# A change to a kernel

A Trainium2 kernel in Tile for eight cores. Each change is traced through the code before it is run; then its result is given, and at the end why.

## The reference

~~~python
import numpy as np
import jax
import jax.numpy as jnp
def _softmax(x, axis=-1):
    return jax.nn.softmax(x, axis=axis)
def _gelu(x):
    return jax.nn.gelu(x, approximate=True)
def _silu(x):
    return jax.nn.silu(x)
def _sigmoid(x):
    return jax.nn.sigmoid(x)
def _layernorm(x, axis=-1, eps=1e-05):
    m = jnp.mean(x, axis=axis, keepdims=True)
    v = jnp.var(x, axis=axis, keepdims=True)
    return (x - m) / jnp.sqrt(v + eps)
def _scatter_add(tgt, idx, src, axis=0):
    return tgt.at[idx].add(src)
def _segment_sum(src, seg, n):
    return jax.ops.segment_sum(src, seg, n)
kernel_name = 'mk_flamingo_gated_d1_seqx_r8_fe298c'
def setup_float32(seed: int=0):
    np.random.seed(seed)
    _w = jnp.asarray
    def _rec_inputs():
        import jax
        import jax.numpy as jnp
        _rk = jax.random.key(0)
        x = -0.0003929 + 0.9999 * jax.random.normal(jax.random.fold_in(_rk, 1), (32, 56, 256), jnp.float32)
        _lenS = 56 - jax.random.randint(jax.random.fold_in(_rk, 7), (32,), 0, max(1, 56 // 4) + 1, jnp.int32)
        _lenS2 = 1500 - jax.random.randint(jax.random.fold_in(_rk, 8), (32,), 0, max(1, 1500 // 4) + 1, jnp.int32)
        _ctx_2048P = jax.random.normal(jax.random.fold_in(_rk, 11), (32, 16, 256), jnp.float32)
        _ctx_2048c = jax.random.dirichlet(jax.random.fold_in(_rk, 511), 0.3 * jnp.ones((16,), jnp.float32), (32, 1500))
        _ctx_2048t = jnp.einsum('bsk,bkd->bsd', _ctx_2048c, _ctx_2048P)
        _ctx_2048t = _ctx_2048t * jax.lax.rsqrt(jnp.mean(jnp.square(_ctx_2048t)) + 1e-12) * 0.953939
        ctx_2048 = -0.000514642 + 1.00011 * (_ctx_2048t + 0.3 * jax.random.normal(jax.random.fold_in(_rk, 611), (32, 1500, 256), jnp.float32))
        _g = jax.random.normal(jax.random.fold_in(_rk, 9001), (2, 1), jnp.float32)
        _g = jnp.sign(_g) * jnp.maximum(jnp.abs(_g), 1.0) + (_g == 0) * 1.0
        g_xattn = _g[0]
        g_ffn = _g[1]
        return (x, ctx_2048, g_xattn, g_ffn)
    x, ctx_2048, g_xattn, g_ffn = _rec_inputs()
    def _L0_xattn_setup():
        import jax, jax.numpy as jnp
        import numpy as np
        DIM = 256
        NHEADS = 32
        HEAD_DIM = DIM // NHEADS
        EPS = 1e-06
        def _rmsnorm(t):
            return t * jax.lax.rsqrt(jnp.mean(t * t, axis=-1, keepdims=True) + EPS)
        key = jax.random.key(0)
        kx, kc, kq, kk, kv = jax.random.split(key, 5)
        x = jax.random.normal(kx, (2, 512, DIM), dtype=jnp.float32)
        context = jax.random.normal(kc, (2, 64, DIM), dtype=jnp.float32)
        std = 0.02
        Wq = jax.random.normal(kq, (DIM, DIM), dtype=jnp.float32) * std
        Wk = jax.random.normal(kk, (DIM, DIM), dtype=jnp.float32) * std
        Wv = jax.random.normal(kv, (DIM, DIM), dtype=jnp.float32) * std
        return {'x': x, 'context': context, 'Wq': Wq, 'Wk': Wk, 'Wv': Wv}
    _L0_xattn_all = _L0_xattn_setup()
    _L0_xattn_in = {k: v for k, v in _L0_xattn_all.items() if k in ('Wq', 'Wk', 'Wv')}
    del _L0_xattn_all
    def _L0_ffn_setup():
        import jax, jax.numpy as jnp
        import numpy as np
        import math
        N_EMBD = 256
        N_HEAD = 16
        HEAD_DIM = N_EMBD // N_HEAD
        B, T = (2, 256)
        key = jax.random.key(0)
        k1, k2, k3 = jax.random.split(key, 3)
        x = jax.random.normal(k1, (B, T, N_EMBD), dtype=jnp.float32)
        W_gate = jax.random.normal(k2, (N_HEAD, N_EMBD), dtype=jnp.float32) * 0.02
        W_qkv = jax.random.normal(k3, (3 * N_EMBD, N_EMBD), dtype=jnp.float32) * 0.02
        return {'x': x, 'W_gate': W_gate, 'W_qkv': W_qkv}
    _L0_ffn_all = _L0_ffn_setup()
    _L0_ffn_in = {k: v for k, v in _L0_ffn_all.items() if k in ('W_gate', 'W_qkv')}
    del _L0_ffn_all
    return {'x': x, 'ctx_2048': ctx_2048, 'g_xattn': g_xattn, 'g_ffn': g_ffn, 'L0_xattn_Wq': _L0_xattn_in['Wq'], 'L0_xattn_Wk': _L0_xattn_in['Wk'], 'L0_xattn_Wv': _L0_xattn_in['Wv'], 'L0_ffn_W_gate': _L0_ffn_in['W_gate'], 'L0_ffn_W_qkv': _L0_ffn_in['W_qkv']}
def reference_float32(x, ctx_2048, g_xattn, g_ffn, L0_xattn_Wq, L0_xattn_Wk, L0_xattn_Wv, L0_ffn_W_gate, L0_ffn_W_qkv):
    import jax
    import jax.numpy as jnp
    def _L0_xattn_ref(x, context, Wq, Wk, Wv):
        import jax, jax.numpy as jnp
        import numpy as np
        DIM = 256
        NHEADS = 32
        HEAD_DIM = DIM // NHEADS
        EPS = 1e-06
        def _rmsnorm(t):
            return t * jax.lax.rsqrt(jnp.mean(t * t, axis=-1, keepdims=True) + EPS)
        b, n, _ = x.shape
        m = context.shape[1]
        q = x @ Wq.T
        k_raw = context @ Wk.T
        v_raw = context @ Wv.T
        q = q.reshape(b, n, NHEADS, HEAD_DIM).transpose(0, 2, 1, 3)
        kv = jnp.concatenate([k_raw, v_raw], axis=-1)
        kv = kv.reshape(b, m, NHEADS, HEAD_DIM, 2)
        k = kv[..., 0].transpose(0, 2, 1, 3)
        v = kv[..., 1].transpose(0, 2, 1, 3)
        q = _rmsnorm(q)
        k = _rmsnorm(k)
        scale = HEAD_DIM ** (-0.5)
        scores = jnp.einsum('bhnd,bhmd->bhnm', q, k) * scale
        attn = jax.nn.softmax(scores, axis=-1)
        out = jnp.einsum('bhnm,bhmd->bhnd', attn, v)
        return out.transpose(0, 2, 1, 3).reshape(b, n, NHEADS * HEAD_DIM)
    def _L0_ffn_ref(x, W_gate, W_qkv):
        import jax, jax.numpy as jnp
        import numpy as np
        import math
        N_EMBD = 256
        N_HEAD = 16
        HEAD_DIM = N_EMBD // N_HEAD
        B, T = (2, 256)
        Bb, Tt, C = x.shape
        H, hd = (N_HEAD, HEAD_DIM)
        gating = jax.nn.softmax(x @ W_gate.T, axis=-1)
        idx = jnp.argmax(gating, axis=-1)
        indicator = jax.nn.one_hot(idx, H, dtype=gating.dtype)
        top1_val = jnp.max(gating, axis=-1, keepdims=True)
        gating_top1 = indicator * top1_val
        qkv = x @ W_qkv.T
        q, k, v = jnp.split(qkv, 3, axis=-1)
        k = k.reshape(Bb, Tt, H, hd)
        v = v.reshape(Bb, Tt, H, hd)
        k_shared = jnp.einsum('bth,bthd->btd', indicator, k)
        v_shared = jnp.einsum('bth,bthd->btd', gating_top1, v)
        q = q.reshape(Bb, Tt, H, hd).transpose(0, 2, 1, 3)
        att = jnp.einsum('bhqd,bkd->bhqk', q, k_shared) * (1.0 / math.sqrt(hd))
        causal = jnp.tril(jnp.ones((Tt, Tt), dtype=bool))
        att = jnp.where(causal[None, None, :, :], att, -jnp.inf)
        att = jax.nn.softmax(att, axis=-1)
        y = jnp.einsum('bhqk,bkd->bhqd', att, v_shared)
        y = y.transpose(0, 2, 1, 3).reshape(Bb, Tt, C)
        return y
    x = x + jnp.tanh(g_xattn[0]) * _L0_xattn_ref(_layernorm(x, axis=-1), ctx_2048, L0_xattn_Wq, L0_xattn_Wk, L0_xattn_Wv)
    x = x + jnp.tanh(g_ffn[0]) * _L0_ffn_ref(_layernorm(x, axis=-1), L0_ffn_W_gate, L0_ffn_W_qkv)
    return x
_drawn_inputs = setup_float32
def setup_float32(seed=0):
    import zlib
    import numpy as np
    out = dict(_drawn_inputs(seed))
    spreads = {}
    factors = {'L0_ffn_W_gate': 3.874, 'L0_ffn_W_qkv': 3.272}
    for name, (base, spread) in spreads.items():
        noise = np.random.default_rng([zlib.crc32(name.encode()), seed]).standard_normal(out[name].shape)
        drawn = base * np.exp(spread * noise) if base else spread * noise
        out[name] = jnp.asarray(drawn.astype(out[name].dtype))
    for name, factor in factors.items():
        out[name] = (out[name] * factor).astype(out[name].dtype)
    return out
def setup_inputs():
    return {k: jnp.asarray(v).astype(jnp.bfloat16) for k, v in setup_float32(0).items()}
def reference(**inputs):
    out = reference_float32(**{k: v.astype(jnp.float32) for k, v in inputs.items()})
    return jax.tree.map(lambda v: v.astype(jnp.bfloat16), out)
~~~

## The kernel

This version passes the check below. Lines that stand in the diff are not repeated here, as marked.

~~~python
import concourse.bass as bass
import concourse.tile as tile
from concourse import mybir
BF = mybir.dt.bfloat16
F32 = mybir.dt.float32
U32 = mybir.dt.uint32
ACTF = mybir.ActivationFunctionType
ALU = mybir.AluOpType
AX = mybir.AxisListType
ENG = mybir.EngineType
NB = 4
NT = 56
# ... lines 13 to 21 stand in the diff
    ax = ("core_a", "core_b", "hbm")
    return {"x": (ax, None, None), "ctx_2048": (ax, None, None)}
def kernel(tc, ins, outs):
    with tc.manual_schedule(engines={ENG.PE, ENG.Activation, ENG.DVE, ENG.Pool}):
        body(tc, ins, outs)
def body(tc, ins, outs):
    nc = tc.nc
    x, ctx = ins["x"], ins["ctx_2048"]
    out = outs[0]
    Wq, Wk, Wv = ins["L0_xattn_Wq"], ins["L0_xattn_Wk"], ins["L0_xattn_Wv"]
    Wg, Wqkv = ins["L0_ffn_W_gate"], ins["L0_ffn_W_qkv"]
    with (
        tc.sbuf_pool(name="const", bufs=1) as cp,
        tc.sbuf_pool(name="work", bufs=2) as wp,
        tc.psum_pool(name="ps_s", bufs=3) as psS,
        tc.psum_pool(name="ps_x", bufs=1) as psX,
# ... lines 38 to 83 stand in the diff
        P = [cp.tile([128, 32, 64], BF, name=f"P{i}") for i in range(NP)]
        for t in P:
            nc.gpsimd.memset(t[:, :, NT:64], 0.0)
        nc.gpsimd.memset(kT[:, :, :, CT:128], 0.0)
        bm4 = cp.tile([128, 2, 2], BF, name="bm4")
        bm16 = cp.tile([128, 8], BF, name="bm16")
        with nc.allow_low_precision(reason="exact 0/1 masks"):
            nc.vector.tensor_reduce(bm4[:], ident[:].rearrange("p (j g d i) -> p g i j d", j=4, g=2, i=2), AX.XY, ALU.add)
            nc.vector.tensor_reduce(bm16[:], ident[:].rearrange("p (a d) -> p a d", a=8), AX.X, ALU.add)
        qbd = [cp.tile([128, 2, 4, NT], BF, name=f"qbd{b}") for b in range(NB)]
        att = [cp.tile([128, 32, 8], F32, name=f"att{p}") for p in range(2)]
        acc = [cp.tile([128, 16, 17], F32, name=f"acc{b}") for b in range(NB)]
        def X(shape, dt, nm):
# ... lines 97 to 130 stand in the diff
            nc.vector.bn_aggr(mv[:], st[:])
            rstd = wp.tile([128, 1], F32, name="rstd" + tag)
# ... lines 133 to 195 stand in the diff
            nc.gpsimd.tensor_tensor(t2[:], t1[:, :, 0:2], t1[:, :, 2:4], ALU.add)
# ... lines 197 to 219 stand in the diff
            pr = [psS.tile([128, 2, 512], F32, name="s", tag="s") for _ in range(2)]
            pairs[c] = pr
            for h in range(2):
                for j in range(4):
                    sl = slice(32 * j, 32 * j + 32)
                    nc.tensor.matmul(pr[j // 2][:, j % 2, 224 * h:224 * h + 224], kT[sl, h, c],
                                     qbd[b][sl, h].rearrange("p a n -> p (a n)"), start=(h == 0), stop=True,
                                     skip_group_check=True)
        def st_E(c, t):
            Pt = P[c % NP]
# ... lines 230 to 240 stand in the diff
                        for g2 in range(2):
# ... lines 242 to 248 stand in the diff
                nc.vector.tensor_copy(acc[b][:], ps[:])
            else:
                nc.vector.tensor_tensor(acc[b][:], ps[:], acc[b][:], ALU.add)
        def finish(b):
            p, b2 = b // 2, b % 2
            rec = wp.tile([128, 16], F32, name="rec")
            nc.vector.reciprocal(rec[:], acc[b][:, :, 16])
            av = att[p][:].rearrange("p (g two) d -> p g two d", two=2)
            for o in range(2):
                nc.vector.tensor_tensor(
                    av[64 * b2:64 * b2 + NT, :, o, :], acc[b][64 * o:64 * o + NT, :, 8 * o:8 * o + 8],
                    rec[64 * o:64 * o + NT].unsqueeze(2).to_broadcast([NT, 16, 8]), ALU.mult)
        tg = cp.tile([128, 2], F32, name="tg")
        cmask = cp.tile([128, 8, NT], BF, name="cmask")
        iota16 = cp.tile([128, 16], F32, name="iota16")
        ebuf = cp.tile([128, 16, 64], BF, name="ebuf")
        vbd = [cp.tile([128, 2, 17], BF, name=f"vbd{b2}") for b2 in range(2)]
        w2T = cp.tile([128, 2, 6, 128], BF, name="w2T")
        wgT = cp.tile([128, 2, 16], BF, name="wgT")
        def ffn_consts():
            ng = cp.tile([128, 2], F32, name="ng")
            nc.vector.tensor_scalar(ng[:], gx[:], -1.0, None, ALU.mult)
            ga = cp.tile([128, 2], F32, name="ga")
            nc.vector.tensor_tensor(ga[:], gx[:], ng[:], ALU.max)
            ge = cp.tile([128, 2], F32, name="ge")
            nc.scalar.activation(ge[:], ga[:], ACTF.Exp, scale=-2.0)
            gn = cp.tile([128, 2], F32, name="gn")
            nc.vector.tensor_scalar(gn[:], ge[:], -1.0, 1.0, ALU.mult, ALU.add)
            gs = cp.tile([128, 2], F32, name="gs")
            nc.vector.tensor_scalar(gs[:], gx[:], 0.0, 2.0, ALU.is_ge, ALU.mult)
            nc.vector.tensor_scalar(gs[:], gs[:], -1.0, None, ALU.add)
            nc.vector.tensor_tensor(gn[:], gn[:], gs[:], ALU.mult)
            gd = cp.tile([128, 2], F32, name="gd")
            nc.vector.tensor_scalar(gd[:], ge[:], 1.0, None, ALU.add)
            nc.vector.reciprocal(gd[:], gd[:])
            nc.vector.tensor_tensor(tg[:], gn[:], gd[:], ALU.mult)
            yield
            nc.gpsimd.memset(cmask[:], 0.0)
            for b2 in range(2):
                sl = slice(64 * b2, 64 * b2 + 64)
                nc.gpsimd.affine_select(out=cmask[sl], in_=cmask[sl], pattern=[[0, 8], [-1, NT]],
                                        compare_op=ALU.is_ge, fill=-1e30, base=0, channel_multiplier=1)
            nc.gpsimd.iota(iota16[:], pattern=[[1, 16]], base=0, channel_multiplier=0,
                           allow_small_or_imprecise_dtypes=True)
            nc.gpsimd.memset(ebuf[:], 0.0)
            for p in range(2):
                nc.gpsimd.memset(att[p][:], 0.0)
            for b2 in range(2):
                nc.gpsimd.memset(vbd[b2][:], 0.0)
                for o in range(2):
                    nc.gpsimd.memset(vbd[b2][64 * o:64 * o + 64, o, 16:17], 1.0)
            yield
            for k0 in (0, 3):
                ps = X([128, 2, 3, 128], BF, "wt")
                for ch in range(2):
                    for k in range(3):
                        nc.tensor.transpose(ps[:, ch, k], wqkv_n[:, k0 + k, 128 * ch:128 * ch + 128], ident[:])
                nc.vector.tensor_copy(w2T[:, :, k0:k0 + 3], ps[:])
                yield
            ps = X([128, 2, 16], BF, "wt")
            for ch in range(2):
                nc.tensor.transpose(ps[:, ch], wg_n[:, 128 * ch:128 * ch + 128], ident[0:16, 0:16])
            nc.vector.tensor_copy(wgT[:], ps[:])
# ... lines 312 to 370 stand in the diff
                nc.tensor.matmul(pas[h][:], ident[:], cmask[:], start=True, stop=False, skip_group_check=True)
                for b2 in range(2):
# ... lines 373 to 378 stand in the diff
                pav = pas[h][:].rearrange("p (h k) -> p h k", k=NT)
                nc.vector.tensor_reduce(am[:, h], pav, AX.X, ALU.max)
                nc.vector.tensor_tensor(asb[:, h], pav, am[:, h].unsqueeze(2).to_broadcast([128, 8, NT]), ALU.subtract)
                nc.scalar.activation(ebuf[:, 8 * h:8 * h + 8, 0:NT], asb[:, h], ACTF.Exp, scale=0.25)
            yield
            pe = X([128, 8, 128], BF, "pe")
            ev = ebuf[:].rearrange("p (j two) k -> p j (two k)", two=2)
            for j in range(8):
                nc.tensor.transpose(pe[:, j], ev[:, j], ident[:])
            eT = wp.tile([128, 8, 128], BF, name="eT", bufs=1)
            nc.vector.tensor_copy(eT[:], pe[:])
            yield
            py = X([128, 8, 34], F32, "py")
            for j in range(8):
                for b2 in range(2):
                    sl = slice(64 * b2, 64 * b2 + 64)
                    nc.tensor.matmul(py[sl, j], eT[:, j, sl], vbd[b2][:].rearrange("p o e -> p (o e)"),
                                     start=True, stop=True)
            pyv = py[:].rearrange("p j (o e) -> p (j o) e", o=2)
            ry = wp.tile([128, 16], F32, name="ry")
            nc.vector.reciprocal(ry[:], pyv[:, :, 16])
            yn = wp.tile([128, 16, 16], F32, name="yn")
            nc.vector.tensor_tensor(yn[:], pyv[:, :, 0:16], ry[:].unsqueeze(2).to_broadcast([128, 16, 16]), ALU.mult)
            xo = wp.tile([128, D], BF, name="xo")
            nc.vector.scalar_tensor_tensor(xo[:], yn[:].rearrange("p h d -> p (h d)"), tg[:, 1:2], x1[:],
                                           ALU.mult, ALU.add)
            res[p] = xo
            yield
        every = [cp.tile([128, 8, D], BF, name=f"every{p}") for p in range(2)]
        out_v = out[:].rearrange("(r q b) n f -> q b n r f", q=2, b=2)
        def send(p, xo):
            with tc.collective(replica_groups=[list(range(8))], shared_outs=[every[p][:]], sems=1) as cc:
                (recv,) = cc.sems
                cc.remote_dma_broadcast_einops(every[p][:], xo[:], remote_sem=recv, repeat="R p f -> S p R f")
                cc.wait_inc(recv, 16, acquire=[every[p][:]])
            for b2 in range(2):
# ... lines 415 to 505 stand in the diff
~~~

## The check

Each version is built for the chip and then run in the instruction-level simulator with its race detector on. The run must end, and the outputs must be finite and agree with the reference within bounds. A version can fail by a data race, a semaphore race, a deadlock, NaN or inf, wrong values, a read of memory that it has not written, or a refusal by the build. The simulator fills memory that was never written with NaN and refuses most reads of bytes that still belong to an earlier tile. Tile gives a tile its slot at its first write; tiles of one tag take their slots in the order in which the code first writes them, while other ready work may be reordered; a deadlock over slots is found when the kernel is built. The race detector takes semaphore waits and drains, with what follows from them, as order. Queue order serves between TensorE's matmuls and transposes, except in the row-tile case below; on another engine it does not order a compute instruction's write after an earlier compute instruction's read, whatever the distance. It also counts as data races, when nothing orders them, two engines on one PSUM bank and 32-partition quadrant, reads included; two matmuls from different row tiles of one tiling mode into one bank and quadrant; and two Pool instructions in which different Q7 cores both read or both write the same 16 partitions, the cores being counted from each operand's start partition. A wait on an engine's compute instruction covers its earlier compute instructions. Most reads of SBUF or PSUM bytes last written under another tensor's name are refused, padding included.

## Change 1, to the kernel above

~~~diff
--- before.py
+++ after.py
@@ -13,9 +13,13 @@
 D = 256
 CT = 125
 NCH = 12
-GC = 4
 NC = NB * NCH
-NG = NC // GC
+GROUPS = [(0, 2), (2, 2), (4, 4), (8, 4)] + [(12 + 4 * i, 4) for i in range(9)]
+NG = len(GROUPS)
+LOC = {}
+for _g, (_a, _n) in enumerate(GROUPS):
+    for _k in range(_n):
+        LOC[_a + _k] = (_g, _k)
 SC8 = 8 ** -0.5
 GS = 18
 def input_shard_spec():
@@ -38,46 +42,40 @@
         tc.psum_pool(name="ps_y", bufs=1) as psY,
     ):
         nc.scalar.preload_act_table_set("natural_log_exp_and_others")
+        ident = cp.tile([128, 128], BF, name="ident")
+        nc.gpsimd.memset(ident[:], 1.0)
+        nc.gpsimd.affine_select(out=ident[:], in_=ident[:], pattern=[[-1, 128]], compare_op=ALU.is_equal,
+                                fill=0.0, base=0, channel_multiplier=1)
         ctx_sb = [cp.tile([CT, NCH, D], BF, name=f"ctx{b}") for b in range(NB)]
-        xt = [cp.tile([128, D], BF, name=f"xt{p}") for p in range(2)]
-        wk_n = cp.tile([128, 2, D], BF, name="wk_n")
-        wv_n = cp.tile([128, 2, D], BF, name="wv_n")
+        xx = cp.tile([128, 2, D], BF, name="xx")
+        xt = [xx[:, p] for p in range(2)]
+        wcat = cp.tile([128, 2, 2, D], BF, name="wcat")
         wq_n = cp.tile([128, 2, D], BF, name="wq_n")
         wqkv_n = cp.tile([128, 6, D], BF, name="wqkv_n")
         wg_n = cp.tile([16, D], BF, name="wg_n")
         gx = cp.tile([128, 2], BF, name="gx")
-        for p in range(2):
-            nc.vector.memset(xt[p][:], 0.0)
+        nc.vector.memset(xx[:], 0.0)
         ctx_v = [ctx[b].rearrange("(p j) d -> p j d", j=NCH) for b in range(NB)]
-        wk_v = Wk[:].rearrange("(i two) c -> i two c", two=2)
-        wv_v = Wv[:].rearrange("(i two) c -> i two c", two=2)
-        nc.sync.dma_start(out=ctx_sb[0][:, 0:GC, :], in_=ctx_v[0][:, 0:GC, :])
-        nc.sync.dma_start(out=wk_n[:, 0, :], in_=wk_v[:, 0, :])
-        nc.sync.dma_start(out=wk_n[:, 1, :], in_=wv_v[:, 0, :])
-        nc.sync.dma_start(out=wv_n[:, 0, :], in_=wk_v[:, 1, :])
-        nc.sync.dma_start(out=wv_n[:, 1, :], in_=wv_v[:, 1, :])
-        for p in range(2):
-            for b2 in range(2):
-                nc.scalar.dma_start(out=xt[p][64 * b2:64 * b2 + NT, :], in_=x[2 * p + b2])
-            if p == 0:
-                nc.scalar.dma_start(out=wq_n[:], in_=Wq[:].rearrange("(h i) c -> i h c", i=128))
-        nc.sync.dma_start(out=ctx_sb[0][:, GC:, :], in_=ctx_v[0][:, GC:, :])
+        x_v = x[:].rearrange("(p b) n d -> b n p d", b=2)
+        nc.sync.dma_start(out=ctx_sb[0][:, 0:4, :], in_=ctx_v[0][:, 0:4, :])
+        nc.scalar.dma_start(out=xx[0:NT], in_=x_v[0])
+        nc.sync.dma_start(out=wcat[:, 0], in_=Wk[:].rearrange("(i two) c -> i two c", two=2))
+        nc.scalar.dma_start(out=xx[64:64 + NT], in_=x_v[1])
+        nc.sync.dma_start(out=wcat[:, 1], in_=Wv[:].rearrange("(i two) c -> i two c", two=2))
+        nc.scalar.dma_start(out=wq_n[:], in_=Wq[:].rearrange("(h i) c -> i h c", i=128))
+        nc.sync.dma_start(out=ctx_sb[0][:, 4:, :], in_=ctx_v[0][:, 4:, :])
         for b in range(1, NB):
             nc.sync.dma_start(out=ctx_sb[b][:], in_=ctx_v[b])
         nc.sync.dma_start(out=gx[:, 0:1], in_=ins["g_xattn"][:].unsqueeze(0).to_broadcast([128, 1]))
         nc.sync.dma_start(out=gx[:, 1:2], in_=ins["g_ffn"][:].unsqueeze(0).to_broadcast([128, 1]))
         nc.sync.dma_start(out=wqkv_n[:], in_=Wqkv[:].rearrange("(h i) c -> i h c", i=128))
         nc.sync.dma_start(out=wg_n[:], in_=Wg[:])
-        ident = cp.tile([128, 128], BF, name="ident")
-        nc.gpsimd.memset(ident[:], 1.0)
-        nc.gpsimd.affine_select(out=ident[:], in_=ident[:], pattern=[[-1, 128]], compare_op=ALU.is_equal,
-                                fill=0.0, base=0, channel_multiplier=1)
         eps6 = cp.tile([128, 1], F32, name="eps6")
         nc.vector.memset(eps6[:], 1e-6)
         eps5 = cp.tile([128, 1], F32, name="eps5")
         nc.vector.memset(eps5[:], 1e-5)
         kT = cp.tile([128, 2, NC, 128], BF, name="kT")
-        kv = [cp.tile([CT, GC, 32, GS], BF, name=f"kv{g}") for g in range(NG)]
+        kv = [cp.tile([CT, n, 32, GS], BF, name=f"kv{g}") for g, (_, n) in enumerate(GROUPS)]
         for g in range(NG):
             nc.gpsimd.memset(kv[g][:, :, 16:32, 16:17], 1.0)
         NP = 5
@@ -97,34 +95,24 @@
             return psX.tile(shape, dt, name=nm, tag="x")
         def Y(shape, dt, nm):
             return psY.tile(shape, dt, name=nm, tag="y")
-        wkvT = cp.tile([128, 2, 512], BF, name="wkvT")
-        wqT = cp.tile([128, 2, D], BF, name="wqT")
-        def trans_w(alloc, src, h):
-            ps = alloc([128, 2, 128], BF, "wt")
-            for c in range(2):
-                nc.tensor.transpose(ps[:, c], src[:, h, 128 * c:128 * c + 128], ident[:])
-            return ps
-        def perm(ap):
-            return ap.rearrange("p c (g i d) -> p c g d i", i=2, d=8)
-        def prep_q(h, alloc):
-            ps = trans_w(alloc, wq_n, h)
-            for c in range(2):
-                nc.vector.tensor_copy(wqT[:, c, 128 * h:128 * h + 128].rearrange("p (g d i) -> p g d i", d=8, i=2),
-                                      perm(ps[:])[:, c])
-        def prep_k(h, alloc):
-            ps = trans_w(alloc, wk_n, h)
-            for c in range(2):
-                nc.vector.tensor_copy(wkvT[:, c, 128 * h:128 * h + 128].rearrange("p (g d i) -> p g d i", d=8, i=2),
-                                      perm(ps[:])[:, c])
-        def prep_v(h, alloc):
-            ps = trans_w(alloc, wv_n, h)
-            nc.vector.tensor_copy(wkvT[:, :, 256 + 128 * h:384 + 128 * h], ps[:])
+        wkvT = cp.tile([128, 4, 2, 128], BF, name="wkvT")
+        wqT = cp.tile([128, 2, 2, 128], BF, name="wqT")
+        def prep(srcs, dst, permute, alloc, eng):
+            ps = alloc([128, 2, 2, 128], BF, "wt")
+            for h in range(2):
+                for c in range(2):
+                    nc.tensor.transpose(ps[:, h, c], srcs[h][:, 128 * c:128 * c + 128], ident[:])
+            if permute:
+                eng(dst.rearrange("p h c (g d i) -> p (h c g) d i", d=8, i=2),
+                    ps[:].rearrange("p h c (g i d) -> p (h c g) d i", i=2, d=8))
+            else:
+                eng(dst, ps[:])
         def rsqrt_(dst, src, scale, epst, n, tag):
             t = wp.tile([128, n], F32, name="rs" + tag)
             p = src.shape[0]
             nc.scalar.activation(t[0:p], src, ACTF.Ln, bias=epst[0:p], scale=scale)
             nc.scalar.activation(dst, t[0:p], ACTF.Exp, scale=-0.5)
-        def layernorm_T(src, tag, alloc):
+        def layernorm_T(src, tag, alloc, evac):
             st = wp.tile([128, 6], F32, name="st" + tag)
             mv = wp.tile([128, 2], F32, name="mv" + tag)
             nc.vector.bn_stats(st[:], src)
@@ -133,63 +121,81 @@
             rsqrt_(rstd[:], mv[:, 1:2], 1.0, eps5, 1, "ln" + tag)
             h = wp.tile([128, D], BF, name="h" + tag)
             nc.vector.tensor_scalar(h[:], src, mv[:, 0:1], rstd[:], ALU.subtract, ALU.mult)
+            yield
             ps = alloc([128, 2, 128], BF, "hT")
             for c in range(2):
                 nc.tensor.transpose(ps[:, c, :], h[:, 128 * c:128 * c + 128], ident[:])
             hT = wp.tile([128, 2, 128], BF, name="hT" + tag)
-            nc.vector.tensor_copy(hT[:], ps[:])
-            return hT
-        def qpath(p, alloc):
-            hT = layernorm_T(xt[p][:], "q", alloc)
-            yield
-            ps = alloc([128, D], F32, "qps")
+            evac(hT[:], ps[:])
+            yield hT
+        def qpath(p, alloc, evac):
+            ln = layernorm_T(xt[p], "q", alloc, evac)
+            next(ln)
+            yield
+            hT = next(ln)
+            yield
+            ps = alloc([128, 2, 8, 8, 2], F32, "qps")
             for c in range(2):
-                nc.tensor.matmul(ps[:], hT[:, c, :], wqT[:, c], start=(c == 0), stop=(c == 1))
-            q = wp.tile([128, 16, 8, 2], F32, name="q_sb")
-            nc.vector.tensor_copy(q[:].rearrange("p g d i -> p (g d i)"), ps[:])
-            sq = wp.tile([128, 16, 8, 2], F32, name="q_sq")
-            nc.vector.tensor_tensor(sq[:], q[:], q[:], ALU.mult)
+                nc.tensor.matmul(ps[:], hT[:, c, :], wqT[:, :, c], start=(c == 0), stop=(c == 1))
+            pq = ps[:].rearrange("p h g d i -> p (h g) d i")
+            sq = wp.tile([128, 16, 8, 2], F32, name="q_sq", bufs=1)
+            nc.scalar.activation(sq[:], pq, ACTF.Square)
             ss = wp.tile([128, 16, 2], F32, name="q_ss")
             nc.vector.tensor_reduce(ss[:], sq[:].rearrange("p g d i -> p g i d"), AX.X, ALU.add)
             r = wp.tile([128, 16, 2], F32, name="q_r")
             rsqrt_(r[:].rearrange("p g i -> p (g i)"), ss[:].rearrange("p g i -> p (g i)"), 0.125, eps6, 32, "q")
             qh = wp.tile([128, 16, 8, 2], BF, name="q_h")
-            nc.vector.tensor_tensor(qh[:], q[:], r[:].unsqueeze(2).to_broadcast([128, 16, 8, 2]), ALU.mult)
+            nc.vector.tensor_tensor(qh[:], pq, r[:].unsqueeze(2).to_broadcast([128, 16, 8, 2]), ALU.mult)
             yield
             pt = alloc([128, 2, 128], BF, "qT")
             qf = qh[:].rearrange("p g d i -> p (g d i)")
             for c in range(2):
                 nc.tensor.transpose(pt[:, c, :], qf[:, 128 * c:128 * c + 128], ident[:])
             qT = wp.tile([128, 2, 128], BF, name="qT_sb")
-            nc.vector.tensor_copy(qT[:], pt[:])
+            evac(qT[:], pt[:])
             for b2 in range(2):
                 b = 2 * p + b2
-                eng = nc.vector if b == 0 else nc.gpsimd
                 for c in range(2):
+                    eng = nc.vector if (b, c) == (0, 0) else nc.gpsimd
                     eng.tensor_tensor(
                         qbd[b][:, c], qT[:, c, 64 * b2:64 * b2 + NT].unsqueeze(1).to_broadcast([128, 4, NT]),
                         bm4[:].rearrange("p g i -> p (g i)").unsqueeze(2).to_broadcast([128, 4, NT]), ALU.mult)
             yield
         cTs, rss, kns = {}, {}, {}
-        def st_T(G, alloc=None):
-            b, k0 = G // 3, (G % 3) * GC
-            ps = (alloc or Y)([128, 2, GC, 128], BF, "cT")
-            for k in range(GC):
+        def st_T(G, alloc=None, evac=None):
+            c0, n = GROUPS[G]
+            b, k0 = c0 // NCH, c0 % NCH
+            ps = (alloc or Y)([128, 2, n, 128], BF, "cT")
+            for k in range(n):
                 for c in range(2):
                     nc.tensor.transpose(ps[:, c, k, 0:CT], ctx_sb[b][:, k0 + k, 128 * c:128 * c + 128],
                                         ident[0:CT, 0:CT])
-            cTs[G] = wp.tile([128, 2, GC, CT], BF, name="cT_sb", bufs=3)
-            nc.vector.tensor_copy(cTs[G][:], ps[:, :, :, 0:CT])
-            rss[G] = wp.tile([CT, GC, 16, 2], F32, name="kss", bufs=3)
-        def st_KV(G, k, alloc=None):
+            cTs[G] = wp.tile([128, 2, n, CT], BF, name="cT_sb", bufs=3)
+            (evac or nc.vector.tensor_copy)(cTs[G][:], ps[:, :, :, 0:CT])
+            rss[G] = wp.tile([CT, n, 16, 2], F32, name="kss", bufs=3)
+        def st_KV(u, alloc=None, mode="pool"):
+            G, k = LOC[u]
             cT = cTs[G]
             ps = (alloc or X)([128, 32, 16], F32, "kvp")
             for c in range(2):
-                nc.tensor.matmul(ps[0:CT], cT[:, c, k], wkvT[:, c], start=(c == 0), stop=(c == 1))
-            nc.vector.tensor_copy(kv[G][:, k, :, 0:16], ps[0:CT])
+                nc.tensor.matmul(ps[0:CT], cT[:, c, k], wkvT[:, :, c], start=(c == 0), stop=(c == 1))
+            kk = kv[G][:, k, 0:16, 0:16]
             sq = wp.tile([CT, 16, 8, 2], F32, name="ksq", bufs=2)
-            kk = kv[G][:, k, 0:16, 0:16]
+            if mode == "act":
+                nc.scalar.activation(sq[:].rearrange("p g d i -> p g (d i)"), ps[0:CT, 0:16], ACTF.Square)
+                nc.vector.tensor_copy(kk, ps[0:CT, 0:16])
+                nc.scalar.copy(kv[G][:, k, 16:32, 0:16], ps[0:CT, 16:32])
+                nc.vector.tensor_reduce(rss[G][:, k], sq[:].rearrange("p g d i -> p g i d"), AX.X, ALU.add)
+                return
+            if mode == "split":
+                nc.vector.tensor_copy(kk, ps[0:CT, 0:16])
+                nc.scalar.copy(kv[G][:, k, 16:32, 0:16], ps[0:CT, 16:32])
+            else:
+                nc.vector.tensor_copy(kv[G][:, k, :, 0:16], ps[0:CT])
             nc.gpsimd.tensor_tensor(sq[:].rearrange("p g d i -> p g (d i)"), kk, kk, ALU.mult)
+            if mode == "last":
+                return lambda: nc.vector.tensor_reduce(rss[G][:, k], sq[:].rearrange("p g d i -> p g i d"),
+                                                       AX.X, ALU.add)
             t1 = wp.tile([CT, 16, 4, 2], F32, name="kt1", bufs=2)
             nc.gpsimd.tensor_tensor(t1[:], sq[:, :, 0:4], sq[:, :, 4:8], ALU.add)
             t2 = wp.tile([CT, 16, 2, 2], F32, name="kt2", bufs=2)
@@ -197,23 +203,26 @@
             nc.gpsimd.tensor_tensor(rss[G][:, k], t2[:, :, 0], t2[:, :, 1], ALU.add)
         rts = {}
         def st_LE(G):
-            rts[G] = wp.tile([CT, GC, 16, 2], BF, name="kr_r", bufs=3)
+            n = GROUPS[G][1]
+            rts[G] = wp.tile([CT, n, 16, 2], BF, name="kr_r", bufs=3)
             rsqrt_(rts[G][:].rearrange("p k g i -> p (k g i)"), rss[G][:].rearrange("p k g i -> p (k g i)"),
-                   0.125, eps6, GC * 32, "k")
+                   0.125, eps6, n * 32, "k")
         def st_mul(G):
-            kn = wp.tile([CT, GC, 16, 8, 2], BF, name="kn", bufs=2)
+            n = GROUPS[G][1]
+            kn = wp.tile([CT, n, 16, 8, 2], BF, name="kn", bufs=2)
             kns[G] = kn
-            for k in range(GC):
+            for k in range(n):
                 nc.vector.tensor_tensor(
                     kn[:, k], kv[G][:, k, 0:16, 0:16].rearrange("p g (d i) -> p g d i", i=2),
                     rts[G][:, k].unsqueeze(2).to_broadcast([CT, 16, 8, 2]), ALU.mult)
-        def st_kT(G, alloc=None):
-            ps = (alloc or Y)([128, 2, GC, 128], BF, "kTp")
-            for k in range(GC):
+        def st_kT(G, alloc=None, evac=None):
+            c0, n = GROUPS[G]
+            ps = (alloc or Y)([128, 2, n, 128], BF, "kTp")
+            for k in range(n):
                 kf = kns[G][:, k].rearrange("p g d i -> p (g d i)")
                 for h in range(2):
                     nc.tensor.transpose(ps[:, h, k, 0:CT], kf[:, 128 * h:128 * h + 128], ident[0:CT, 0:CT])
-            nc.vector.tensor_copy(kT[:, :, GC * G:GC * G + GC, 0:CT], ps[:, :, :, 0:CT])
+            (evac or nc.vector.tensor_copy)(kT[:, :, c0:c0 + n, 0:CT], ps[:, :, :, 0:CT])
         pairs = {}
         def st_S(c):
             b = c // NCH
@@ -230,11 +239,11 @@
             nc.scalar.activation(
                 Pt[:, 16 * t:16 * t + 16, 0:NT].rearrange("p (j s) n -> p j s n", j=2),
                 pairs[c][t][:, :, 0:448].rearrange("p j (s n) -> p j s n", n=NT), ACTF.Exp, scale=SC8)
-        def st_PV(c):
+        def st_PV(c, n=2):
             b = c // NCH
             ps = Y([128, 16, 17], F32, "pv")
             first = True
-            for cc in (c, c + 1):
+            for cc in range(c, c + n):
                 Pt = P[cc % NP]
                 for j in range(4):
                     for h in range(2):
@@ -242,7 +251,8 @@
                             sidx = (j * 2 + h) * 2 + g2
                             gp = 8 * h + 2 * j + g2
                             nc.tensor.matmul(ps[:, gp], Pt[0:CT, 2 * sidx:2 * sidx + 2].rearrange("p a n -> p (a n)"),
-                                             kv[cc // GC][:, cc % GC, 16 + gp, 0:17], start=first, stop=(cc == c + 1),
+                                             kv[LOC[cc][0]][:, LOC[cc][1], 16 + gp, 0:17], start=first,
+                                             stop=(cc == c + n - 1),
                                              skip_group_check=True)
                             first = False
             if c % NCH == 0:
@@ -312,59 +322,60 @@
             yield
         def ffn(p, res):
             x1 = wp.tile([128, D], F32, name="x1")
-            nc.vector.scalar_tensor_tensor(x1[:], att[p][:].rearrange("p h d -> p (h d)"), tg[:, 0:1], xt[p][:],
+            nc.vector.scalar_tensor_tensor(x1[:], att[p][:].rearrange("p h d -> p (h d)"), tg[:, 0:1], xt[p],
                                            ALU.mult, ALU.add)
-            hT = layernorm_T(x1[:], "f", X)
-            yield
+            ln = layernorm_T(x1[:], "f", X, nc.vector.tensor_copy)
+            next(ln)
+            yield
+            hT = next(ln)
+            yield
+            pg = Y([128, 2, 256], F32, "pg")
+            for c in range(2):
+                nc.tensor.matmul(pg[:, 1, 0:16], hT[:, c], wgT[:, c], start=(c == 0), stop=(c == 1))
             pkv = X([128, 2, 16, 16], F32, "pkv")
             for c in range(2):
                 nc.tensor.matmul(pkv[:], hT[:, c], w2T[:, c, 2:6], start=(c == 0), stop=(c == 1))
-            pg = Y([128, 2, 256], F32, "pg")
-            for c in range(2):
-                nc.tensor.matmul(pg[:, 1, 0:16], hT[:, c], wgT[:, c], start=(c == 0), stop=(c == 1))
             for h in range(2):
                 for c in range(2):
                     nc.tensor.matmul(pg[:, 0, 128 * h:128 * h + 128], w2T[:, c, h], hT[:, c],
                                      start=(c == 0), stop=(c == 1))
             lg = wp.tile([128, 16], F32, name="lg")
             nc.vector.tensor_copy(lg[:], pg[:, 1, 0:16])
-            qTf = wp.tile([128, 2, 128], BF, name="qTf")
-            nc.vector.tensor_copy(qTf[:].rearrange("p a b -> p (a b)"), pg[:, 0])
             mx = wp.tile([128, 8], F32, name="mx")
             nc.vector.max(mx[:], lg[:])
             mi = wp.tile([128, 8], U32, name="mi")
             nc.vector.max_index(mi[:], mx[:], lg[:])
             mif = wp.tile([128, 1], F32, name="mif")
             nc.vector.tensor_copy(mif[:], mi[:, 0:1])
-            oh = wp.tile([128, 16], F32, name="oh")
-            nc.vector.tensor_scalar(oh[:], iota16[:], mif[:], None, ALU.is_equal)
             nmx = wp.tile([128, 1], F32, name="nmx")
             nc.vector.tensor_scalar(nmx[:], mx[:, 0:1], -1.0, None, ALU.mult)
             eg = wp.tile([128, 16], F32, name="eg")
             se = wp.tile([128, 1], F32, name="se")
             nc.scalar.activation(eg[:], lg[:], ACTF.Exp, bias=nmx[:], accum_out=se[:])
+            oh = wp.tile([128, 16], F32, name="oh")
+            nc.vector.tensor_scalar(oh[:], iota16[:], mif[:], None, ALU.is_equal)
             tmp = wp.tile([128, 2, 16, 16], F32, name="ktmp", bufs=1)
-            for kq in range(2):
+            sel = wp.tile([128, 2, 16], F32, name="sel")
+            def select(kq):
                 nc.vector.tensor_tensor(tmp[:, kq], pkv[:, kq].rearrange("p h d -> p d h"),
                                         oh[:].unsqueeze(1).to_broadcast([128, 16, 16]), ALU.mult)
-            sel = wp.tile([128, 2, 16], F32, name="sel")
-            nc.vector.tensor_reduce(sel[:], tmp[:], AX.X, ALU.add)
+                nc.vector.tensor_reduce(sel[:, kq], tmp[:, kq], AX.X, ALU.add)
+            select(0)
             krep = wp.tile([128, 8, 16], BF, name="krep")
             nc.vector.tensor_copy(krep[:], sel[:, 0:1, :].to_broadcast([128, 8, 16]))
-            top1 = wp.tile([128, 1], F32, name="top1")
-            nc.vector.reciprocal(top1[:], se[:])
-            yield
-            pkT = X([128, 128], BF, "pkT")
+            qTf = wp.tile([128, 2, 128], BF, name="qTf")
+            nc.vector.tensor_copy(qTf[:].rearrange("p a b -> p (a b)"), pg[:, 0])
+            yield
+            pkT = Y([128, 128], BF, "pkT")
             nc.tensor.transpose(pkT[:], krep[:].rearrange("p a d -> p (a d)"), ident[:])
             kbd = wp.tile([128, 2, 8, NT], BF, name="kbd", bufs=1)
             for b2 in range(2):
                 nc.vector.tensor_tensor(
                     kbd[:, b2], pkT[:, 64 * b2:64 * b2 + NT].unsqueeze(1).to_broadcast([128, 8, NT]),
                     bm16[:].unsqueeze(2).to_broadcast([128, 8, NT]), ALU.mult)
-            for b2 in range(2):
-                sl = slice(64 * b2, 64 * b2 + 64)
-                for o in range(2):
-                    nc.vector.tensor_scalar(vbd[b2][64 * o:64 * o + 64, o, 0:16], sel[sl, 1], top1[sl], None, ALU.mult)
+            select(1)
+            top1 = wp.tile([128, 1], F32, name="top1")
+            nc.vector.reciprocal(top1[:], se[:])
             yield
             pas = [alloc([128, 448], F32, "pa") for alloc in (X, Y)]
             for h in range(2):
@@ -373,6 +384,10 @@
                     sl = slice(64 * b2, 64 * b2 + 64)
                     nc.tensor.matmul(pas[h][sl], qTf[:, h, sl], kbd[:, b2], start=False, stop=True,
                                      skip_group_check=True)
+            for b2 in range(2):
+                sl = slice(64 * b2, 64 * b2 + 64)
+                for o in range(2):
+                    nc.gpsimd.tensor_scalar(vbd[b2][64 * o:64 * o + 64, o, 0:16], sel[sl, 1], top1[sl], None, ALU.mult)
             am = wp.tile([128, 2, 8], F32, name="am")
             asb = wp.tile([128, 2, 8, NT], F32, name="asb", bufs=1)
             for h in range(2):
@@ -415,91 +430,88 @@
                 nc.sync.dma_start(out=out_v[p, b2], in_=every[p][64 * b2:64 * b2 + NT])
         def S_(shape, dt, nm):
             return psS.tile(shape, dt, name=nm, tag="s")
-        q0 = qpath(0, S_)
-        q1 = qpath(1, S_)
-        st_T(0)
-        prep_k(0, S_)
-        prep_k(1, S_)
-        prep_v(0, S_)
-        prep_v(1, S_)
-        st_KV(0, 0, S_)
-        st_KV(0, 1, S_)
-        prep_q(0, S_)
-        prep_q(1, S_)
+        vcopy, acopy = nc.vector.tensor_copy, nc.scalar.copy
+        q0 = qpath(0, S_, acopy)
+        q1 = qpath(1, X, vcopy)
         next(q0)
-        st_KV(0, 2, S_)
-        st_KV(0, 3, S_)
+        st_T(0, S_, vcopy)
+        st_T(1, Y, acopy)
+        prep([wcat[:, 0, 0], wcat[:, 1, 0]], wkvT[:, 0:2], True, X, vcopy)
+        prep([wcat[:, 0, 1], wcat[:, 1, 1]], wkvT[:, 2:4], False, S_, acopy)
+        prep([wq_n[:, 0], wq_n[:, 1]], wqT[:], True, S_, vcopy)
+        st_KV(0, S_, "act")
+        next(q0)
+        st_KV(1, S_, "act")
+        st_T(2, Y, vcopy)
         next(q0)
         st_LE(0)
+        st_KV(2, X, "act")
+        st_KV(3, Y, "act")
         st_mul(0)
-        st_T(1)
+        st_kT(0, S_, vcopy)
         next(q0)
-        st_kT(0)
-        next(q1)
-        st_KV(1, 0)
-        st_KV(1, 1)
-        plan = {}
-        def at(t, f, *a):
-            plan.setdefault(t, []).append((f, a))
+        st_KV(4, X, "split")
+        st_LE(1)
+        st_mul(1)
+        st_T(3, Y, acopy)
+        st_KV(5, S_, "split")
+        st_kT(1, Y, vcopy)
+        st_KV(6, X, "pool")
         fc = ffn_consts()
         res = {}
         f0, f1 = ffn(0, res), ffn(1, res)
-        at(0, lambda: next(q1))
-        at(0, st_KV, 1, 2)
-        at(0, st_KV, 1, 3)
-        at(1, lambda: next(q1))
-        at(1, st_T, 2)
-        at(2, st_KV, 2, 0)
-        at(3, st_KV, 2, 1)
-        at(3, st_kT, 1)
-        at(4, st_KV, 2, 2)
-        at(5, st_KV, 2, 3)
-        le = {2: [(st_LE, 1)]}
-        mu = {3: [1]}
-        at(5, st_T, 3)
-        le[6] = [(st_LE, 2)]
-        mu[7] = [2]
-        at(7, st_kT, 2)
+        pre, mid, post = {}, {}, {}
+        def at(d, t, f, *a):
+            d.setdefault(t, []).append((f, a))
+        at(mid, 0, st_KV, 7)
+        at(post, 1, st_LE, 2)
+        at(post, 1, st_mul, 2)
+        at(pre, 3, st_kT, 2)
         for G in range(3, NG):
-            A = 4 * G
+            A, n = GROUPS[G]
             if G > 3:
-                at(A - 7, st_T, G)
-            for k in range(GC):
-                at(A - 6 + k, st_KV, G, k)
-            le.setdefault(A - 2, []).append((st_LE, G))
-            mu.setdefault(A - 1, []).append(G)
-            at(A - 1, st_kT, G)
-        for i, t in enumerate((9, 11, 13, 15, 17)):
-            at(t, lambda: next(fc))
-        for t in range(NC - 1 - 7, NC - 1):
-            at(t, lambda: next(f0, None))
-        sent0 = False
+                at(pre, A - 11, st_T, G)
+            for k in range(n):
+                at(mid, A - 8 + k, st_KV, A + k)
+            at(post, A - 3, st_LE, G)
+            at(post, A - 3, st_mul, G)
+            at(pre, A - 1, st_kT, G)
+        for t in (6, 8, 10, 12):
+            at(post, t, lambda: next(q1))
+        for t in (9, 13, 15, 17, 19):
+            at(post, t, lambda: next(fc))
+        for t in (34, 36, 40, 41, 43, 45, 46):
+            at(post, t, lambda: next(f0))
+        tail_red = None
         for c in range(NC):
-            for G in mu.get(c, []):
-                st_mul(G)
             st_S(c)
             st_E(c, 0)
-            for f, G in le.get(c, []):
-                f(G)
+            for f, a in post.get(c, []):
+                if f is st_LE:
+                    f(*a)
             st_E(c, 1)
-            for f, a in plan.get(c, []):
-                if f is not st_KV and f is not st_T and f is not st_kT:
-                    f(*a)
-            for f, a in plan.get(c, []):
-                if f is st_KV:
-                    f(*a)
-            for f, a in plan.get(c, []):
-                if f is st_T or f is st_kT:
-                    f(*a)
+            for f, a in pre.get(c, []):
+                f(*a)
+            for f, a in mid.get(c, []):
+                u = a[0]
+                r = f(u, None, "last" if u >= 8 and u % 4 == 3 else "pool")
+            if tail_red:
+                tail_red()
+            tail_red = r if c in mid else None
             if c % 2 == 0 and c > 0:
                 st_PV(c - 2)
                 if c % NCH == 0:
                     finish((c - 1) // NCH)
-            if 0 in res and not sent0:
-                send(0, res[0])
-                sent0 = True
-        st_PV(NC - 2)
+            if c == NC - 1:
+                st_PV(NC - 2, 1)
+            for f, a in post.get(c, []):
+                if f is not st_LE:
+                    f(*a)
+        st_PV(NC - 1, 1)
         finish(NB - 1)
+        next(f0, None)
+        next(f1)
+        send(0, res[0])
         for _ in f1:
             pass
         send(1, res[1])
~~~

### Trace

1. Hunks in order.
 - Constants: `GC` goes; `GROUPS` holds 13 groups (2, 2, 4, 4, then nine of 4) and `LOC` maps chunk to (group, index).
 - Loads: `xx`, `wcat`, fewer DMAs, `ident` first.
 - Weights: `prep`, with `wkvT` and `wqT` in a new layout.
 - `layernorm_T` becomes a generator, and `qpath` gains a step.
 - `st_T`, `st_KV`, `st_LE`, `st_mul`, `st_kT` take group sizes; `st_KV` has modes act, split, pool and last.
 - `st_PV` takes a count.
 - `ffn` gains a step, holds `pkv` longer and moves the `vbd` scaling to Pool.
 - Driver: new preamble, `pre`/`mid`/`post` plans, and new trip numbers for `q1`, `fc`, `f0`.

2. Groups. The starts are 0, 2, 4, 8, 12, ..., 44, and 2+2+4+4+36 = 48 = `NC`. No group crosses a batch of 12. `LOC[2]=(1,0)`, `LOC[7]=(2,3)`, `LOC[47]=(12,3)`. Consistent.

3. Loads. `x_v[0]` is [56, 2, 256], into `xx[0:56]`; `x_v[1]` goes to `xx[64:120]`. Partitions 56-63 and 120-127 come from `nc.vector.memset(xx[:], 0.0)`. `wcat[:, 0]` receives Wk as [128, 2, 256]. No unwritten bytes here.

4. Do the weights keep their meaning? `prep([wcat[:, 0, 0], wcat[:, 1, 0]], wkvT[:, 0:2], True...)` takes the even rows of Wk, then of Wv, as the old `wk_n` did. The second call takes the odd rows. `wkvT[:, :, c]` reads 4 x 128 = 512 columns in the old order. The permuted merge (h c g) has strides 256, 128, 16, which are contiguous. The columns match.

5. New operands. ScalarE reads `ps` in PSUM and writes SBUF for Square and copy; the PSUM page allows ScalarE reads. `qh` takes `pq` from PSUM and `r` from SBUF, so one PSUM tensor input only. The Pool `tensor_scalar` reads `sel` and `top1` and writes `vbd`, all SBUF. For b2=0, o=1, cores 0-3 read partitions 0-63 and write 64-127; both o for one b2 read `sel` with the same cores. The full `vbd` memset lies about thirty trips earlier, and Tile tracks that overlapping write. No conflict is found.

6. Preamble. `next(q0)` is called four times: h, hT, qh, then `qbd[0]` and `qbd[1]`. `st_KV(0)` and `st_KV(1)` precede `st_LE(0)`; chunks 2 and 3 precede `st_LE(1)`. Chunks 4, 5, 6 use group 2 after `st_T(2, Y, vcopy)`. `kT` for chunks 0-3 is written before trip 0.

7. Loop, first trips. Trip 0 mid: `st_KV(7)` and `st_KV(8)`. Trip 1: `st_LE(2)`, then `st_mul(2)` in post. Trip 3 pre: `st_kT(2)`, before `st_S(4)`. For A=8, the KVs are at trips 0-3, LE and mul at 5, kT at 7. For A=44, the KVs are at 36-39, LE at 41, kT at 43.

8. Does the delayed reduction arrive in time? Chunk 11 is "last" at trip 3; its lambda runs at trip 4 after `st_KV(12)`, and `st_LE(3)` is at 5. `ksq` has two buffers: chunk 12 takes chunk 10's slot while chunk 11's stays live. For chunk 47 the lambda runs at trip 40 and LE at 41. Both fit.

9. Slots `cT_sb` and `kss` have three buffers. Group 4 reuses group 1's; its readers (`st_KV(2)`, `st_KV(3)`, `st_LE(1)`) are in the preamble. Group 5's first `kss` write is at trip 8, after `st_LE(2)` at trip 1. No wait points forward.

10. X and Y have one slot each. `pkv` (X) is written in ffn step 3 and last read by `select(1)` in step 4. For `f0` these are trips 40 and 41. The last `st_KV` is at 39, and nothing else takes X between. In step 4 `pkT` uses Y, and `pg` has been read out in step 3. Step 5 at trip 43 takes X and Y after `st_kT(12)`. The X slot therefore cannot deadlock.

11. Generator counts. `ffn` yields after h, hT, select(0), top1, the `pa` stage, eT, and `res[p] = xo`: seven, matching (34, 36, 40, 41, 43, 45, 46). `q1` has four nexts, at 6, 8, 10, 12, before `qbd[2]` is needed at 24.

12. `fc` has five yields and five nexts, now `(9, 13, 15, 17, 19)` where they were `(9, 11, 13, 15, 17)`. What does the second next do? It runs from the first `yield`, after `tg`, to the second, and contains `for p in range(2): nc.gpsimd.memset(att[p][:], 0.0)`. So this memset now runs at trip 13, in post.

13. When is `att` first written with results? `if c % NCH == 0: finish((c - 1) // NCH)` fires at c = 12 with b = 0. Then p = 0 and b2 = 0, and `finish` writes `av[0:56, :, o, :]` in `att[0]`. Trip 12 comes before trip 13. Formerly the memset ran at trip 11, ahead of it.

14. Does anything rewrite the rows? `finish(1)` at trip 24 writes partitions 64-119 of `att[0]`; `finish(2)` and `finish(3)` write `att[1]`. Batch 0's rows 0-55 are written once, then zeroed at 13. Could the engines swap the two? Tile tracks the overlapping writes by DVE and Pool in code order, so the memset lands second with a wait. That also means no race is reported.

15. Consequence. At trip 34 `f0` reads `att[0]`: `x1 = att * tg + x`. For batch 0 on every core this becomes x alone. The attention term has |tanh(g)| at least 0.76 (|g| is at least 1), times averaged values whose unaveraged spread is about 0.02 x 16 = 0.32. Its loss also enters the layernorm and the argmax gate, where a changed head replaces k and v for a token. One batch in four is affected, with finite values.

16. Tail. `st_PV(46, 1)` at trip 47, then `st_PV(47, 1)`, both accumulate to `acc[3]`, since 46 % 12 and 47 % 12 are not 0. `finish(3)` precedes `next(f1)`. `send(0)` has `res[0]` from trip 46. No fault here.

17. Weighing. Steps 12 to 15 give one fault, certain on every schedule because Tile orders the writes by code. No race, deadlock or unwritten read stands ahead of it; the Pool `tensor_scalar` across partition halves is the remaining small doubt. The forecast is a run that ends with finite outputs, in which the first batch of each core lacks its cross-attention term and disagrees with the reference.

Verdict before the run: it gives wrong values (chance of passing: 4 in 100).

### Result

The version gave wrong values.

~~~text
AssertionError: relative error 7.033425e-02 > 2e-2
assert 0.07033425319902238 < 0.02
~~~

## Trying a fix

Steps 12 to 15 found it: the second next of `fc` at trip 13 zeroes `att[0]` after `finish(0)` at trip 12. The message's 0.07033425319902238 against 0.02 is the output's relative error with batch 0's attention term lost. Trip 11 restores the order.

~~~diff
--- before.py
+++ after.py
@@ -479,5 +479,5 @@
         for t in (6, 8, 10, 12):
             at(post, t, lambda: next(q1))
-        for t in (9, 13, 15, 17, 19):
+        for t in (9, 11, 15, 17, 19):
             at(post, t, lambda: next(fc))
         for t in (34, 36, 40, 41, 43, 45, 46):
~~~

The zeroing of `att` now precedes `finish(0)` by one trip, so all four batches keep their rows and the padding stays zero. There are still five nexts, and the moved part takes no X or Y slot and no SBUF that was not already taken. The other transposes keep their trips. The failing run ended without a race report, so the remaining risk is a smaller numerical fault hidden below the first error. Chance of passing: 93 in 100.

The patched version passed the check.

The run confirms that advancing the second stretch of `fc` at trip 11 is enough for the check; the patched version was not run on a chip. The patch cures the fault. It gives up only the two-trip delay of that stretch. It moves the other fills of the stretch too. The fill could also stand beside the allocation of `att`, before the loop.

## Why change 1 failed

The deciding rule comes from the code: the zero fill of each `att[p]` must be traced before the first `finish` that writes that tile. At trip 13 only the fill of `att[0]` came too late; that of `att[1]` still preceded `finish(2)`. Tile keeps overlapping writes in the order in which the code makes them, so it guards whatever order the driver gives and cannot tell a fill from a result. Before the change the list `(9, 11, 13, 15, 17)` protected these rows. A chip would lose the same rows, because the order is in the program itself.

The trace in hindsight. Steps 12 and 13 decided it, and steps 14 and 15 complete it with the missing rewrite of rows 0 to 55 and the read at trip 34.

The doubt of step 17, the Pool `tensor_scalar` into `vbd` after the full memset, rested on Tile tracking that overlap. The patched version keeps both lines and the check accepts them. The same pass leaves the slot and generator counts of steps 8 to 11 standing under the check, with the second stretch of `fc` now at trip 11. Step 15 gives only the spread before averaging, so it predicts no size for the error, and no run isolates the batch.

To carry over. When a change shifts the trips at which a generator is advanced, list every initialising write inside each stretch and compare its new place with the first producer and the first reader of the same bytes. Where a zero fill lands after a producer whose bytes it overlaps and before their last reader, Tile orders the two, so the fill erases data without any race being reported.
